# Closing stage of the pipelined kNN graph-conv plus Mamba kernel: finishing step generators before batch-norm aggregation

A Trainium2 kernel in Tile, reviewed for correctness before it was run.

## The reference

~~~python
import numpy as np
import jax
import jax.numpy as jnp
def _softmax(x, axis=-1):
    return jax.nn.softmax(x, axis=axis)
def _gelu(x):
    return jax.nn.gelu(x, approximate=True)
def _silu(x):
    return jax.nn.silu(x)
def _sigmoid(x):
    return jax.nn.sigmoid(x)
def _layernorm(x, axis=-1, eps=1e-5):
    m = jnp.mean(x, axis=axis, keepdims=True)
    v = jnp.var(x, axis=axis, keepdims=True)
    return (x - m) / jnp.sqrt(v + eps)
def _scatter_add(tgt, idx, src, axis=0):
    return tgt.at[idx].add(src)
def _segment_sum(src, seg, n):
    return jax.ops.segment_sum(src, seg, n)
kernel_name = 'mk_conv_seq_d2_conv_nchw96_de340c'
def setup_inputs(seed: int = 0):
    np.random.seed(seed)
    _w = jnp.asarray
    def _rec_inputs():
        import jax
        import jax.numpy as jnp
        _gk = jax.random.key(seed)
        x = -0.0001538 + 1 * jax.random.normal(jax.random.fold_in(_gk, 1), (16, 96, 64, 64), jnp.float32)
        return x
    x = _rec_inputs()
    def _L0_conv_setup():
        import jax, jax.numpy as jnp
        import numpy as np
        WS = 8
        K = 9
        BN_EPS = 1e-05
        def conv1x1(x, w, b):
            return jnp.einsum('bchw,oc->bohw', x, w) + b[None, :, None, None]
        def affine(x, s, t):
            return x * s[None, :, None, None] + t[None, :, None, None]
        def window_partition(x, ws):
            B, C, H, W = x.shape
            x = x.reshape(B, C, H // ws, ws, W // ws, ws)
            x = x.transpose(0, 2, 4, 1, 3, 5)
            return x.reshape(-1, C, ws, ws)
        def window_reverse(win, ws, B, H, W):
            C = win.shape[1]
            x = win.reshape(B, H // ws, W // ws, C, ws, ws)
            x = x.transpose(0, 3, 1, 4, 2, 5)
            return x.reshape(B, C, H, W)
        def knn_idx(nodes, k):
            nrm = jnp.maximum(jnp.linalg.norm(nodes, axis=-1, keepdims=True), 1e-12)
            xn = nodes / nrm
            sq = jnp.sum(xn * xn, axis=-1, keepdims=True)
            dist = sq - 2.0 * jnp.einsum('bnc,bmc->bnm', xn, xn) + sq.transpose(0, 2, 1)
            _, idx = jax.lax.top_k(-dist, k)
            return idx
        key = jax.random.key(seed)
        ks = jax.random.split(key, 16)
        B, C, H, W = (16, 96, 64, 64)
        O = 2 * C
        def bn(k1, k2, n):
            g = 1.0 + 0.1 * jax.random.normal(k1, (n,), jnp.float32)
            b = 0.1 * jax.random.normal(k2, (n,), jnp.float32)
            return (g, b)
        x = jax.random.normal(ks[0], (B, C, H, W), jnp.float32)
        fc1_w = 0.05 * jax.random.normal(ks[1], (C, C), jnp.float32)
        fc1_b = 0.02 * jax.random.normal(ks[2], (C,), jnp.float32)
        fc1_s, fc1_t = bn(ks[3], ks[4], C)
        ew = 0.05 * jax.random.normal(ks[5], (O, 2 * C), jnp.float32)
        eb = 0.02 * jax.random.normal(ks[6], (O,), jnp.float32)
        es, et = bn(ks[7], ks[8], O)
        fc2_w = 0.05 * jax.random.normal(ks[9], (C, O), jnp.float32)
        fc2_b = 0.02 * jax.random.normal(ks[10], (C,), jnp.float32)
        fc2_s, fc2_t = bn(ks[11], ks[12], C)
        return {'x': x, 'fc1_w': fc1_w, 'fc1_b': fc1_b, 'fc1_s': fc1_s, 'fc1_t': fc1_t, 'ew': ew, 'eb': eb, 'es': es, 'et': et, 'fc2_w': fc2_w, 'fc2_b': fc2_b, 'fc2_s': fc2_s, 'fc2_t': fc2_t}
    _L0_conv_all = _L0_conv_setup()
    _L0_conv_in = {k: v for k, v in _L0_conv_all.items() if k in ('fc1_w', 'fc1_b', 'fc1_s', 'fc1_t', 'ew', 'eb', 'es', 'et', 'fc2_w', 'fc2_b', 'fc2_s', 'fc2_t', )}
    del _L0_conv_all
    def _L1_conv_setup():
        import jax, jax.numpy as jnp
        import numpy as np
        B, C, H, W = (4, 96, 64, 64)
        NLAYERS, DSTATE, EXPAND, DCONV = (2, 16, 2, 4)
        DIN = EXPAND * C
        DTRANK = (C + 15) // 16
        EPS = 1e-05
        def _mamba_block(seq, ln_g, ln_b, in_w, conv_w, conv_b, xproj_w, dt_w, dt_b, A_log, Dp, out_w):
            L = seq.shape[1]
            mu = seq.mean(-1, keepdims=True)
            var = ((seq - mu) ** 2).mean(-1, keepdims=True)
            h = (seq - mu) * jax.lax.rsqrt(var + EPS) * ln_g + ln_b
            xz = h @ in_w
            xs, z = jnp.split(xz, 2, axis=-1)
            xp = jnp.pad(xs, ((0, 0), (DCONV - 1, 0), (0, 0)))
            xc = sum((conv_w[:, k] * xp[:, k:k + L, :] for k in range(DCONV))) + conv_b
            xc = jax.nn.silu(xc)
            dbl = xc @ xproj_w
            dt = dbl[..., :DTRANK]
            Bm = dbl[..., DTRANK:DTRANK + DSTATE]
            Cm = dbl[..., DTRANK + DSTATE:]
            delta = jax.nn.softplus(dt @ dt_w + dt_b)
            A = -jnp.exp(A_log)
            dA = jnp.exp(delta[..., None] * A)
            dBx = delta[..., None] * Bm[:, :, None, :] * xc[..., None]
            def comb(a, b):
                return (a[0] * b[0], b[0] * a[1] + b[1])
            hstates = jax.lax.associative_scan(comb, (dA, dBx), axis=1)[1]
            y = jnp.einsum('blds,bls->bld', hstates, Cm) + Dp * xc
            y = y * jax.nn.silu(z)
            return y @ out_w
        def _forward(x, ln_g, ln_b, in_w, conv_w, conv_b, xproj_w, dt_w, dt_b, A_log, Dp, out_w, gp_w, gp_b, fus_w, fus_b, bn_g, bn_b):
            b, c, h, w = x.shape
            L = h * w
            residual = x
            seq = x.reshape(b, c, L).transpose(0, 2, 1)
            for i in range(NLAYERS):
                seq = seq + _mamba_block(seq, ln_g[i], ln_b[i], in_w[i], conv_w[i], conv_b[i], xproj_w[i], dt_w[i], dt_b[i], A_log[i], Dp[i], out_w[i])
            mamba_out = seq.transpose(0, 2, 1).reshape(b, c, h, w)
            gp = jax.nn.relu(x.mean((2, 3)) @ gp_w.T + gp_b)
            gfull = jnp.broadcast_to(gp[:, :, None, None], (b, c, h, w))
            cat = jnp.concatenate([mamba_out, gfull], axis=1)
            out = jnp.einsum('oc,bchw->bohw', fus_w, cat) + fus_b[None, :, None, None]
            mu = out.mean((0, 2, 3))
            var = out.var((0, 2, 3))
            out = (out - mu[None, :, None, None]) * jax.lax.rsqrt(var + EPS)[None, :, None, None]
            out = out * bn_g[None, :, None, None] + bn_b[None, :, None, None]
            return out + residual
        key = jax.random.key(seed)
        ks = jax.random.split(key, 10)
        s = jnp.float32(0.02)
        f32 = jnp.float32
        inp = {'x': jax.random.normal(ks[0], (B, C, H, W), f32), 'ln_g': jnp.ones((NLAYERS, C), f32), 'ln_b': jnp.zeros((NLAYERS, C), f32), 'in_w': jax.random.normal(ks[1], (NLAYERS, C, 2 * DIN), f32) * s, 'conv_w': jax.random.normal(ks[2], (NLAYERS, DIN, DCONV), f32) * s, 'conv_b': jnp.zeros((NLAYERS, DIN), f32), 'xproj_w': jax.random.normal(ks[3], (NLAYERS, DIN, DTRANK + 2 * DSTATE), f32) * s, 'dt_w': jax.random.normal(ks[4], (NLAYERS, DTRANK, DIN), f32) * s, 'dt_b': jnp.full((NLAYERS, DIN), -4.6, f32), 'A_log': jnp.log(jnp.tile(jnp.arange(1, DSTATE + 1, dtype=f32)[None, None, :], (NLAYERS, DIN, 1))), 'Dp': jnp.ones((NLAYERS, DIN), f32), 'out_w': jax.random.normal(ks[5], (NLAYERS, DIN, C), f32) * s, 'gp_w': jax.random.normal(ks[6], (C, C), f32) * s, 'gp_b': jnp.zeros((C,), f32), 'fus_w': jax.random.normal(ks[7], (C, 2 * C), f32) * s, 'fus_b': jnp.zeros((C,), f32), 'bn_g': jnp.ones((C,), f32), 'bn_b': jnp.zeros((C,), f32)}
        return inp
    _L1_conv_all = _L1_conv_setup()
    _L1_conv_in = {k: v for k, v in _L1_conv_all.items() if k in ('ln_g', 'ln_b', 'in_w', 'conv_w', 'conv_b', 'xproj_w', 'dt_w', 'dt_b', 'A_log', 'Dp', 'out_w', 'gp_w', 'gp_b', 'fus_w', 'fus_b', 'bn_g', 'bn_b', )}
    del _L1_conv_all
    return {
        "x": x,
        "L0_conv_fc1_w": _L0_conv_in["fc1_w"],
        "L0_conv_fc1_b": _L0_conv_in["fc1_b"],
        "L0_conv_fc1_s": _L0_conv_in["fc1_s"],
        "L0_conv_fc1_t": _L0_conv_in["fc1_t"],
        "L0_conv_ew": _L0_conv_in["ew"],
        "L0_conv_eb": _L0_conv_in["eb"],
        "L0_conv_es": _L0_conv_in["es"],
        "L0_conv_et": _L0_conv_in["et"],
        "L0_conv_fc2_w": _L0_conv_in["fc2_w"],
        "L0_conv_fc2_b": _L0_conv_in["fc2_b"],
        "L0_conv_fc2_s": _L0_conv_in["fc2_s"],
        "L0_conv_fc2_t": _L0_conv_in["fc2_t"],
        "L1_conv_ln_g": _L1_conv_in["ln_g"],
        "L1_conv_ln_b": _L1_conv_in["ln_b"],
        "L1_conv_in_w": _L1_conv_in["in_w"],
        "L1_conv_conv_w": _L1_conv_in["conv_w"],
        "L1_conv_conv_b": _L1_conv_in["conv_b"],
        "L1_conv_xproj_w": _L1_conv_in["xproj_w"],
        "L1_conv_dt_w": _L1_conv_in["dt_w"],
        "L1_conv_dt_b": _L1_conv_in["dt_b"],
        "L1_conv_A_log": _L1_conv_in["A_log"],
        "L1_conv_Dp": _L1_conv_in["Dp"],
        "L1_conv_out_w": _L1_conv_in["out_w"],
        "L1_conv_gp_w": _L1_conv_in["gp_w"],
        "L1_conv_gp_b": _L1_conv_in["gp_b"],
        "L1_conv_fus_w": _L1_conv_in["fus_w"],
        "L1_conv_fus_b": _L1_conv_in["fus_b"],
        "L1_conv_bn_g": _L1_conv_in["bn_g"],
        "L1_conv_bn_b": _L1_conv_in["bn_b"],
    }
def reference(x, L0_conv_fc1_w, L0_conv_fc1_b, L0_conv_fc1_s, L0_conv_fc1_t, L0_conv_ew, L0_conv_eb, L0_conv_es, L0_conv_et, L0_conv_fc2_w, L0_conv_fc2_b, L0_conv_fc2_s, L0_conv_fc2_t, L1_conv_ln_g, L1_conv_ln_b, L1_conv_in_w, L1_conv_conv_w, L1_conv_conv_b, L1_conv_xproj_w, L1_conv_dt_w, L1_conv_dt_b, L1_conv_A_log, L1_conv_Dp, L1_conv_out_w, L1_conv_gp_w, L1_conv_gp_b, L1_conv_fus_w, L1_conv_fus_b, L1_conv_bn_g, L1_conv_bn_b):
    import jax
    import jax.numpy as jnp
    def _L0_conv_ref(x, fc1_w, fc1_b, fc1_s, fc1_t, ew, eb, es, et, fc2_w, fc2_b, fc2_s, fc2_t):
        import jax, jax.numpy as jnp
        import numpy as np
        WS = 8
        K = 9
        BN_EPS = 1e-05
        def conv1x1(x, w, b):
            return jnp.einsum('bchw,oc->bohw', x, w) + b[None, :, None, None]
        def affine(x, s, t):
            return x * s[None, :, None, None] + t[None, :, None, None]
        def window_partition(x, ws):
            B, C, H, W = x.shape
            x = x.reshape(B, C, H // ws, ws, W // ws, ws)
            x = x.transpose(0, 2, 4, 1, 3, 5)
            return x.reshape(-1, C, ws, ws)
        def window_reverse(win, ws, B, H, W):
            C = win.shape[1]
            x = win.reshape(B, H // ws, W // ws, C, ws, ws)
            x = x.transpose(0, 3, 1, 4, 2, 5)
            return x.reshape(B, C, H, W)
        def knn_idx(nodes, k):
            nrm = jnp.maximum(jnp.linalg.norm(nodes, axis=-1, keepdims=True), 1e-12)
            xn = nodes / nrm
            sq = jnp.sum(xn * xn, axis=-1, keepdims=True)
            dist = sq - 2.0 * jnp.einsum('bnc,bmc->bnm', xn, xn) + sq.transpose(0, 2, 1)
            _, idx = jax.lax.top_k(-dist, k)
            return idx
        B, C, H, W = x.shape
        tmp = x
        y = affine(conv1x1(x, fc1_w, fc1_b), fc1_s, fc1_t)
        win = window_partition(y, WS)
        Bw = win.shape[0]
        nodes = win.reshape(Bw, C, WS * WS).transpose(0, 2, 1)
        idx = jax.lax.stop_gradient(knn_idx(nodes, K))
        x_j = jax.vmap(lambda n, i: n[i])(nodes, idx)
        x_i = nodes[:, :, None, :]
        feat = jnp.concatenate([jnp.broadcast_to(x_i, x_j.shape), x_j - x_i], axis=-1)
        h = jnp.einsum('bnkc,oc->bnko', feat, ew) + eb
        h = h * es + et
        h = jax.nn.gelu(h, approximate=False)
        h = jnp.max(h, axis=2)
        O = h.shape[-1]
        win_out = h.transpose(0, 2, 1).reshape(Bw, O, WS, WS)
        y = window_reverse(win_out, WS, B, H, W)
        y = affine(conv1x1(y, fc2_w, fc2_b), fc2_s, fc2_t)
        return y + tmp
    def _L1_conv_ref(x, ln_g, ln_b, in_w, conv_w, conv_b, xproj_w, dt_w, dt_b, A_log, Dp, out_w, gp_w, gp_b, fus_w, fus_b, bn_g, bn_b):
        import jax, jax.numpy as jnp
        import numpy as np
        B, C, H, W = (4, 96, 64, 64)
        NLAYERS, DSTATE, EXPAND, DCONV = (2, 16, 2, 4)
        DIN = EXPAND * C
        DTRANK = (C + 15) // 16
        EPS = 1e-05
        def _mamba_block(seq, ln_g, ln_b, in_w, conv_w, conv_b, xproj_w, dt_w, dt_b, A_log, Dp, out_w):
            L = seq.shape[1]
            mu = seq.mean(-1, keepdims=True)
            var = ((seq - mu) ** 2).mean(-1, keepdims=True)
            h = (seq - mu) * jax.lax.rsqrt(var + EPS) * ln_g + ln_b
            xz = h @ in_w
            xs, z = jnp.split(xz, 2, axis=-1)
            xp = jnp.pad(xs, ((0, 0), (DCONV - 1, 0), (0, 0)))
            xc = sum((conv_w[:, k] * xp[:, k:k + L, :] for k in range(DCONV))) + conv_b
            xc = jax.nn.silu(xc)
            dbl = xc @ xproj_w
            dt = dbl[..., :DTRANK]
            Bm = dbl[..., DTRANK:DTRANK + DSTATE]
            Cm = dbl[..., DTRANK + DSTATE:]
            delta = jax.nn.softplus(dt @ dt_w + dt_b)
            A = -jnp.exp(A_log)
            dA = jnp.exp(delta[..., None] * A)
            dBx = delta[..., None] * Bm[:, :, None, :] * xc[..., None]
            def comb(a, b):
                return (a[0] * b[0], b[0] * a[1] + b[1])
            hstates = jax.lax.associative_scan(comb, (dA, dBx), axis=1)[1]
            y = jnp.einsum('blds,bls->bld', hstates, Cm) + Dp * xc
            y = y * jax.nn.silu(z)
            return y @ out_w
        def _forward(x, ln_g, ln_b, in_w, conv_w, conv_b, xproj_w, dt_w, dt_b, A_log, Dp, out_w, gp_w, gp_b, fus_w, fus_b, bn_g, bn_b):
            b, c, h, w = x.shape
            L = h * w
            residual = x
            seq = x.reshape(b, c, L).transpose(0, 2, 1)
            for i in range(NLAYERS):
                seq = seq + _mamba_block(seq, ln_g[i], ln_b[i], in_w[i], conv_w[i], conv_b[i], xproj_w[i], dt_w[i], dt_b[i], A_log[i], Dp[i], out_w[i])
            mamba_out = seq.transpose(0, 2, 1).reshape(b, c, h, w)
            gp = jax.nn.relu(x.mean((2, 3)) @ gp_w.T + gp_b)
            gfull = jnp.broadcast_to(gp[:, :, None, None], (b, c, h, w))
            cat = jnp.concatenate([mamba_out, gfull], axis=1)
            out = jnp.einsum('oc,bchw->bohw', fus_w, cat) + fus_b[None, :, None, None]
            mu = out.mean((0, 2, 3))
            var = out.var((0, 2, 3))
            out = (out - mu[None, :, None, None]) * jax.lax.rsqrt(var + EPS)[None, :, None, None]
            out = out * bn_g[None, :, None, None] + bn_b[None, :, None, None]
            return out + residual
        return _forward(x, ln_g, ln_b, in_w, conv_w, conv_b, xproj_w, dt_w, dt_b, A_log, Dp, out_w, gp_w, gp_b, fus_w, fus_b, bn_g, bn_b)
    def _gn(v, G=32, eps=1e-5):
        B_, C_, H_, W_ = v.shape
        g = v.reshape(B_, G, C_ // G, H_, W_)
        m = jnp.mean(g, axis=(2, 3, 4), keepdims=True)
        s = jnp.var(g, axis=(2, 3, 4), keepdims=True)
        return ((g - m) / jnp.sqrt(s + eps)).reshape(v.shape)
    def _ln_c(v, eps=1e-6):
        m = jnp.mean(v, axis=1, keepdims=True)
        s = jnp.var(v, axis=1, keepdims=True)
        return (v - m) / jnp.sqrt(s + eps)
    def _ln_t(v, eps=1e-5):
        m = jnp.mean(v, axis=-1, keepdims=True)
        s = jnp.var(v, axis=-1, keepdims=True)
        return (v - m) / jnp.sqrt(s + eps)
    def _to_tokens(v):
        B_, C_, H_, W_ = v.shape
        return v.reshape(B_, C_, H_ * W_).transpose(0, 2, 1)
    def _from_tokens(t, like):
        B_, C_, H_, W_ = like.shape
        return t.transpose(0, 2, 1).reshape(B_, C_, H_, W_)
    x = _L0_conv_ref(x, L0_conv_fc1_w, L0_conv_fc1_b, L0_conv_fc1_s, L0_conv_fc1_t, L0_conv_ew, L0_conv_eb, L0_conv_es, L0_conv_et, L0_conv_fc2_w, L0_conv_fc2_b, L0_conv_fc2_s, L0_conv_fc2_t)
    x = _L1_conv_ref(x, L1_conv_ln_g, L1_conv_ln_b, L1_conv_in_w, L1_conv_conv_w, L1_conv_conv_b, L1_conv_xproj_w, L1_conv_dt_w, L1_conv_dt_b, L1_conv_A_log, L1_conv_Dp, L1_conv_out_w, L1_conv_gp_w, L1_conv_gp_b, L1_conv_fus_w, L1_conv_fus_b, L1_conv_bn_g, L1_conv_bn_b)
    return x
~~~

## The kernel before

This version read memory that it had not written, or went out of bounds:

~~~text
RuntimeError: Attempt to read data for sbuf tensor stats_278 (id: 74) accessed memory that's partially uninitialized
~~~

~~~python
from collections import deque
from contextlib import ExitStack
from functools import partial
import concourse.bass as bass
import concourse.tile as tile
from concourse import mybir
from concourse.masks import make_identity
from concourse._compat import with_exitstack
F32 = mybir.dt.float32
U16 = mybir.dt.uint16
AF = mybir.ActivationFunctionType
ALU = mybir.AluOpType
AX = mybir.AxisListType
PSUM = bass.MemoryType.PSUM
DRAM = bass.MemoryType.DRAM
@with_exitstack
def tile_conv_knn_mamba(ctx: ExitStack, tc: tile.TileContext, w: dict, out: bass.AP):
    nc = tc.nc
    x = w["x"]
    NB, C, H, W = x.shape
    L = H * W
    WS = 8
    NN = WS * WS
    K = 9
    KO = K - 1
    NQ = H // WS
    NW = W // WS
    NP = NW // 2
    Q = 512
    QH = Q // 2
    QJ = Q // 128
    O = w["L0_conv_ew"].shape[1]
    NS = w["L1_conv_A_log"].shape[2]
    R = w["L1_conv_dt_w"].shape[1]
    D = w["L1_conv_dt_w"].shape[2]
    NL = w["L1_conv_ln_g"].shape[0]
    NT = w["L1_conv_conv_w"].shape[1]
    HALO = NT - 1
    CB = 64
    NB3 = D // CB
    NPR = NS // 2
    EPS = 1e-5
    assert C == 96 and O == 2 * C and D == 2 * C and WS * W == Q and D == 128 + CB and NN == CB
    const = ctx.enter_context(tc.tile_pool(name="const", bufs=1))
    dram1 = ctx.enter_context(tc.tile_pool(name="dram1", bufs=1, space=DRAM))
    dram = ctx.enter_context(tc.tile_pool(name="dram", bufs=3, space=DRAM))
    ident = const.tile([128, 128], F32, name="ident")
    make_identity(nc, ident)
    cmat = const.tile([C, C], F32, name="cmat")
    nc.vector.tensor_scalar(cmat, ident[:C, :C], -1.0 / C, None, ALU.add)
    node = const.tile([NN, 1], F32, name="node")
    nc.gpsimd.iota(node, pattern=[[0, 1]], base=0, channel_multiplier=1, allow_small_or_imprecise_dtypes=True)
    neg1 = const.tile([128, 1], F32, name="neg1")
    nc.vector.memset(neg1, -1.0)
    eps_t = const.tile([128, 1], F32, name="eps_t")
    nc.vector.memset(eps_t, EPS)
    NOH = 2
    ohs = []
    for i in range(NOH):
        oh = const.tile([128, 2, NN, KO], F32, name=f"oh{i}")
        for j in range(2):
            nc.vector.tensor_copy(
                oh[NN:128, j], ident[NN:128, NN:128].unsqueeze(2).to_broadcast([NN, NN, KO])
            )
        ohs.append(oh)
    NHS = 2
    own = const.tile([NN + 1, NN], F32, name="own")
    nc.vector.memset(own, -0.5)
    nc.vector.tensor_copy(own[:NN], ident[:NN, :NN])
    hss = []
    for i in range(NHS):
        hs = const.tile([NN + 1, NW, NN], F32, name=f"hs{i}")
        nc.vector.tensor_scalar(hs[:NN], ident[:NN, :NN].unsqueeze(1).to_broadcast([NN, NW, NN]), -1e30, None, ALU.mult)
        hss.append(hs)
    def load(name, shape, src):
        t = const.tile(shape, F32, name=name)
        nc.sync.dma_start(out=t, in_=src)
        return t
    def column(name, key, n=1):
        src = w[key].rearrange("(n p o) -> p n o", n=n, o=1)
        return load(name, [C, n, 1], src)
    def compact(name, src):
        t = const.tile([128, 2], F32, name=name)
        src = src.rearrange("(p o) -> p o", o=1)
        nc.sync.dma_start(out=t[:, 0:1], in_=src[:128])
        for h in range(2):
            nc.sync.dma_start(out=t[h * CB : (h + 1) * CB, 1:2], in_=src[128:])
        return t
    def rows(name, src, n):
        t = const.tile([128, 3, n], F32, name=name)
        nc.vector.memset(t, 0.0)
        nc.sync.dma_start(out=t[:, 0, :], in_=src[:128])
        for h in range(2):
            nc.sync.dma_start(out=t[h * CB : (h + 1) * CB, 1 + h, :], in_=src[128:])
        return t
    fc1T = load("fc1T", [C, C], w["L0_conv_fc1_w"])
    fc1_b, fc1_s, fc1_t = (column(f"fc1_{k}", f"L0_conv_fc1_{k}") for k in "bst")
    ewT = load("ewT", [C, 2, O], w["L0_conv_ew"].rearrange("(j p) o -> p j o", p=C))
    e_b, e_s, e_t = (compact(f"e{k}", w[f"L0_conv_e{k}"]) for k in "bst")
    fc2T = rows("fc2T", w["L0_conv_fc2_w"], C)
    fc2_b, fc2_s, fc2_t = (column(f"fc2_{k}", f"L0_conv_fc2_{k}") for k in "bst")
    srow = load("fc2_srow", [128, C], w["L0_conv_fc2_s"].unsqueeze(0).to_broadcast([128, C]))
    nc.vector.tensor_tensor(fc2T, fc2T, srow.unsqueeze(1).to_broadcast([128, 3, C]), ALU.mult)
    for bb, ss, tt in ((fc1_b, fc1_s, fc1_t), (e_b, e_s, e_t), (fc2_b, fc2_s, fc2_t)):
        nc.vector.tensor_tensor(bb, bb, ss, ALU.mult)
        nc.vector.tensor_tensor(bb, bb, tt, ALU.add)
    ewd = const.tile([C, O], F32, name="ewd")
    nc.vector.tensor_tensor(ewd, ewT[:, 0, :], ewT[:, 1, :], ALU.subtract)
    ew1 = ewT[:, 0, :]
    ew2 = ewT[:, 1, :]
    dup = ident.rearrange("p (h c) -> p h c", h=2)
    fold = const.tile([128, CB], F32, name="fold")
    nc.vector.tensor_tensor(fold, dup[:, 0], dup[:, 1], ALU.add)
    bsel = const.tile([R + 2 * NS + 1, NPR, 128], F32, name="bsel")
    nc.vector.tensor_copy(
        bsel.rearrange("k p (h c) -> k (p h) c", h=2),
        ident[: R + 2 * NS + 1, R : R + NS].unsqueeze(2).to_broadcast([R + 2 * NS + 1, NS, CB]),
    )
    ones_c = const.tile([C, 1], F32, name="ones_c")
    nc.vector.memset(ones_c, 1.0)
    mhalf = const.tile([128, QJ], F32, name="mhalf")
    nc.vector.memset(mhalf, -0.5)
    NHN = 2
    hns = []
    for i in range(NHN):
        t = const.tile([C + 1, HALO + Q], F32, name=f"hn{i}")
        nc.vector.memset(t, 1.0)
        hns.append(t)
    dbls = []
    for i in range(2):
        t = const.tile([R + 2 * NS + 1, Q], F32, name=f"dbl{i}")
        nc.vector.memset(t, 1.0)
        dbls.append(t)
    conv_in, z_in, conv_b, xproj, dt_w, a_neg, dp_diag, out_w = ([] for _ in range(8))
    with tc.tile_pool(name="setup", bufs=2) as sp, tc.tile_pool(name="setup_ps", bufs=2, space=PSUM) as spp:
        for i in range(NL):
            iw = sp.tile([C, 2 * D], F32, tag="iw", name=f"in_w{i}")
            nc.sync.dma_start(out=iw, in_=w["L1_conv_in_w"][i])
            g = sp.tile([C, 1], F32, tag="g", name=f"g{i}")
            nc.sync.dma_start(out=g, in_=w["L1_conv_ln_g"][i].rearrange("(p o) -> p o", o=1))
            lb = sp.tile([C, C + 1], F32, tag="lb", name=f"lb{i}")
            nc.vector.memset(lb, 0.0)
            nc.sync.dma_start(out=lb[:, C : C + 1], in_=w["L1_conv_ln_b"][i].rearrange("(p o) -> p o", o=1))
            gw = sp.tile([C, 2 * D], F32, tag="gw", name=f"gw{i}")
            nc.vector.tensor_scalar(gw, iw, g, None, ALU.mult)
            cm = sp.tile([C, C + 1], F32, tag="cm", name=f"cm{i}")
            nc.vector.memset(cm, 0.0)
            nc.vector.tensor_copy(cm[:, :C], cmat)
            pb = spp.tile([C + 1, 2 * D], F32, tag="pb", name=f"pb{i}")
            nc.tensor.matmul(pb, lhsT=cm, rhs=gw, start=True, stop=False)
            nc.tensor.matmul(pb, lhsT=lb, rhs=iw, start=False, stop=True)
            wz = const.tile([C + 1, D], F32, name=f"z_in{i}")
            nc.vector.tensor_copy(wz, pb[:, D:])
            z_in.append(wz)
            cw = sp.tile([C + 1, NT, D], F32, tag="cw", name=f"cw{i}")
            nc.sync.dma_start(
                out=cw.rearrange("p k d -> p (k d)"),
                in_=w["L1_conv_conv_w"][i].rearrange("k d -> (k d)").unsqueeze(0).to_broadcast([C + 1, NT * D]),
            )
            wc = const.tile([C + 1, NT, D], F32, name=f"conv_in{i}")
            nc.vector.tensor_tensor(wc, cw, pb[:, :D].unsqueeze(1).to_broadcast([C + 1, NT, D]), ALU.mult)
            conv_in.append(wc)
            conv_b.append(compact(f"conv_b{i}", w["L1_conv_conv_b"][i]))
            xproj.append(rows(f"xproj{i}", w["L1_conv_xproj_w"][i], R + 2 * NS))
            out_w.append(rows(f"out_w{i}", w["L1_conv_out_w"][i], C))
            dw = const.tile([R + 2 * NS + 1, D], F32, name=f"dt_w{i}")
            nc.vector.memset(dw, 0.0)
            nc.sync.dma_start(out=dw[:R], in_=w["L1_conv_dt_w"][i])
            nc.sync.dma_start(out=dw[R + 2 * NS :], in_=w["L1_conv_dt_b"][i].rearrange("(o d) -> o d", o=1))
            dt_w.append(dw)
            an = const.tile([128, NB3, NPR], F32, name=f"a{i}")
            for k in range(NB3):
                for h in range(2):
                    nc.sync.dma_start(
                        out=an[h * CB : (h + 1) * CB, k, :],
                        in_=w["L1_conv_A_log"][i].rearrange("(k c) (n h) -> h k c n", c=CB, h=2)[h, k],
                    )
            nc.scalar.activation(an, an, AF.Exp)
            nc.vector.tensor_scalar(an, an, -1.0, None, ALU.mult)
            a_neg.append(an)
            dp = compact(f"dp{i}", w["L1_conv_Dp"][i])
            dd = const.tile([128, 2, 128], F32, name=f"dp_diag{i}")
            for j in range(2):
                nc.vector.tensor_scalar(dd[:, j, :], ident, dp[:, j : j + 1], None, ALU.mult)
            dp_diag.append(dd)
    gpT = load("gpT", [C, C], w["L1_conv_gp_w"])
    gp_b = column("gp_b", "L1_conv_gp_b")
    fusT = load("fusT", [C, 2, C], w["L1_conv_fus_w"].rearrange("(j p) o -> p j o", p=C))
    fus_b = column("fus_b", "L1_conv_fus_b")
    bn_g = column("bn_g", "L1_conv_bn_g")
    bn_b = column("bn_b", "L1_conv_bn_b")
    stats = const.tile([C, NB * NQ, nc.vector.BN_STATS_DIM], F32, name="stats")
    x1_d = [dram1.tile([C, L], F32, name=f"x1_d{b}") for b in range(NB)]
    o_d = [dram1.tile([C, L], F32, name=f"o_d{b}") for b in range(NB)]
    main = ExitStack()
    pr = main.enter_context(tc.tile_pool(name="ring", bufs=2))
    pb = main.enter_context(tc.tile_pool(name="ps_b", bufs=1, space=PSUM))
    pd = main.enter_context(tc.tile_pool(name="ps_d", bufs=3, space=PSUM))
    py = main.enter_context(tc.tile_pool(name="ps_y", bufs=1, space=PSUM))
    pm = main.enter_context(tc.tile_pool(name="ps_m", bufs=2, space=PSUM))
    seqs = {}
    between = deque()
    later = []
    NDA = 12
    TABLE = object()
    means = {}
    gcs = {}
    NSEQ = 13
    def half(h):
        return slice(h * CB, (h + 1) * CB)
    closing, opening = [], []
    def apart(products, use):
        closing.append((products, use))
    def close_steps():
        while closing:
            products, use = closing.pop(0)
            opening.append(partial(use, products()))
    def open_steps():
        while opening:
            opening.pop(0)()
    def by_pixel(src, name):
        ps = pm.tile([128, QJ], F32, tag="mm", name=name)
        for j in range(QJ):
            nc.tensor.matmul(
                ps[:, j : j + 1],
                lhsT=src.rearrange("c (p j) -> c j p", j=QJ)[:, j, :],
                rhs=ones_c,
                start=True,
                stop=True,
            )
        return ps
    nodes_of = {}
    chosen_of = {}
    def nearest(b, q):
        nm = f"{b}_{q}"
        xr = pr.tile([C, Q], F32, tag="seq", name=f"x_{nm}", bufs=NSEQ)
        seqs[b, q] = xr
        nc.sync.dma_start(out=xr, in_=x[b].rearrange("c h w -> c (h w)")[:, bass.ts(q, Q)])
        yield
        yield
        pf = pm.tile([C, Q], F32, tag="mm", name=f"pf_{nm}")
        nc.tensor.matmul(pf, lhsT=fc1T, rhs=xr, start=True, stop=True)
        y = pr.tile([C, Q], F32, tag="y0", name=f"y_{nm}")
        nodes_of[b, q] = y
        nc.scalar.activation(
            y.rearrange("p (w r c) -> p r w c", w=NW, r=WS),
            pf.rearrange("p (r w c) -> p r w c", r=WS, w=NW),
            AF.Identity,
            bias=fc1_b[:, 0, :],
            scale=fc1_s[:, 0, :],
        )
        yield
        sq = pr.tile([C, Q], F32, tag="sq", name=f"sq_{nm}")
        nc.gpsimd.tensor_tensor(sq, y, y, ALU.mult)
        yield
        r4 = pr.tile([128, 2, QJ], F32, tag="r4", name=f"r4_{nm}")
        def clamped(ps):
            nc.vector.tensor_scalar(r4[:, 0], ps, 1e-24, None, ALU.max)
            nc.vector.tensor_copy(r4[:, 1], ps)
        apart(partial(by_pixel, sq, f"ss_{nm}"), clamped)
        yield
        nc.gpsimd.tensor_tensor(r4[:, 0], r4[:, 0], mhalf, ALU.pow)
        nc.gpsimd.tensor_tensor(r4[:, 1], r4[:, 1], r4[:, 0], ALU.mult)
        nc.gpsimd.tensor_tensor(r4[:, 1], r4[:, 1], r4[:, 0], ALU.mult)
        yield
        r4_d = dram.tile([2, Q], F32, tag="r4_d", name=f"r4d_{nm}")
        nc.sync.dma_start(out=r4_d.rearrange("t (p j) -> p t j", j=QJ), in_=r4[:, 0:2])
        rn = pr.tile([C, Q], F32, tag="rs", name=f"rn_{nm}")
        nc.sync.dma_start(out=rn, in_=r4_d[0:1, :].to_broadcast([C, Q]))
        hs = hss[(b * NQ + q) % NHS]
        nc.sync.dma_start(out=hs[NN : NN + 1].rearrange("o w j -> o (w j)"), in_=r4_d[1:2, :])
        yield
        yield
        yield
        xn = pr.tile([C, Q], F32, tag="xn", name=f"xn_{nm}", bufs=1)
        nc.gpsimd.tensor_tensor(xn, y, rn, ALU.mult)
        yield
        sc = pm.tile([128, NP, NN], F32, tag="mm", name=f"sc_{nm}")
        hs4 = hs.rearrange("k (p h) j -> k p h j", h=2)
        for h in range(2):
            nc.tensor.matmul(sc[half(h)], lhsT=own, rhs=hs4[:, :, h, :], start=True, stop=False)
            for p in range(NP):
                nodes = xn[:, bass.ts(2 * p + h, NN)]
                nc.tensor.matmul(sc[half(h), p, :], lhsT=nodes, rhs=nodes, start=False, stop=(p == NP - 1))
        scs = pr.tile([128, NP, NN], F32, tag="scs", name=f"scs_{nm}", bufs=1)
        nc.scalar.copy(scs, sc)
        yield
        idx = pr.tile([128, NP, KO], U16, tag="idx", name=f"idx_{nm}")
        for p in range(NP):
            m1 = pr.tile([128, KO], F32, tag="m1", name=f"m1_{nm}_{p}")
            nc.vector.max(m1, scs[:, p, :])
            nc.vector.max_index(idx[:, p, :], m1, scs[:, p, :])
            if p % 2:
                yield
        idx_d = dram.tile([NP, 128, KO], U16, tag="idx_d", name=f"idxd_{nm}")
        nc.sync.dma_start(out=idx_d.rearrange("p i k -> i p k"), in_=idx)
        chosen_of[b, q] = idx_d
    def edges(b, q):
        nm = f"{b}_{q}"
        y = nodes_of.pop((b, q))
        idx_d = chosen_of.pop((b, q))
        hqa = pr.tile([128, Q], F32, tag="hqa", name=f"hqa_{nm}", bufs=1)
        hqb = pr.tile([128, QH], F32, tag="hqb", name=f"hqb_{nm}", bufs=1)
        hqa4 = hqa.rearrange("p (r w c) -> p w r c", r=WS, w=NW)
        hqb4 = hqb.rearrange("p (r w c) -> p w r c", r=WS, w=NP)
        for hf in range(2):
            idb = pr.tile([NN, NP, NN * KO], U16, tag="idb", name=f"idb_{nm}_{hf}", bufs=1)
            nc.sync.dma_start(
                out=idb.rearrange("j w n -> j (w n)"),
                in_=idx_d.rearrange("(s p) i k -> s (p i k)", s=2)[hf : hf + 1].to_broadcast([NN, NP * NN * KO]),
            )
            yield
            yield
            vus = []
            for p in range(2):
                oh = ohs[p]
                used = pr.tile([NN, 1], F32, tag="used", name=f"used_{nm}_{hf}_{p}")
                nc.vector.tensor_scalar(
                    oh[0:NN].rearrange("j w i k -> j w (i k)"),
                    idb[:, 2 * p : 2 * p + 2, :],
                    node,
                    0.0,
                    ALU.is_equal,
                    ALU.add,
                    accum_out=used,
                )
                pv = pm.tile([128, 2, O], F32, tag="mm", name=f"pv_{nm}_{hf}_{p}")
                for h in range(2):
                    nodes = y[:, bass.ts(4 * hf + 2 * p + h, NN)]
                    nc.tensor.matmul(pv[0:NN, h, :], lhsT=nodes, rhs=ew2, start=True, stop=True)
                    nc.tensor.matmul(pv[NN:128, h, :], lhsT=nodes, rhs=ewd, start=True, stop=True)
                vu = pr.tile([128, 2, O], F32, tag="vu", name=f"vu_{nm}_{hf}_{p}")
                nc.scalar.copy(vu, pv)
                vus.append(vu)
                yield
            for p in range(2):
                ohw = [ohs[p][:, h].rearrange("j i k -> j (i k)") for h in range(2)]
                for part in range(3):
                    t = pm.tile([128, Q], F32, tag="mm", name=f"t_{nm}_{hf}_{p}_{part}")
                    if part < 2:
                        nc.tensor.matmul(t, lhsT=vus[p][:, part, :128], rhs=ohw[part], start=True, stop=True)
                    else:
                        for h in range(2):
                            nc.tensor.matmul(
                                t[half(h)], lhsT=vus[p][:, h, 128:], rhs=ohw[h], start=True, stop=True
                            )
                    g = pr.tile([128, Q], F32, tag="da", name=f"g_{nm}_{hf}_{p}_{part}", bufs=NDA)
                    j = part // 2
                    nc.scalar.activation(g, t, AF.Gelu, bias=e_b[:, j : j + 1], scale=e_s[:, j : j + 1])
                    w2 = 2 * hf + p
                    later.append(
                        partial(
                            nc.vector.tensor_reduce,
                            hqb4[:, w2] if part == 2 else hqa4[:, 2 * w2 + part],
                            g.rearrange("p (r c k) -> p r c k", r=WS, k=KO),
                            AX.X,
                            ALU.max,
                        )
                    )
                if p == 0:
                    yield TABLE
            if hf == 0:
                t = pm.tile([128, Q], F32, tag="mm", name=f"ta_{nm}")
                nc.tensor.matmul(t, lhsT=ew1[:, :128], rhs=y, start=True, stop=True)
                sa = pr.tile([128, Q], F32, tag="sa", name=f"sa_{nm}", bufs=1)
                nc.scalar.activation(
                    sa.rearrange("p (r w c) -> p r w c", r=WS, w=NW),
                    t.rearrange("p (w r c) -> p r w c", r=WS, w=NW),
                    AF.Gelu,
                    bias=e_b[:, 0:1],
                    scale=e_s[:, 0:1],
                )
                t = pm.tile([128, QH], F32, tag="mm", name=f"tb_{nm}")
                y4 = y.rearrange("c (p h i) -> c h p i", h=2, i=NN)
                for h in range(2):
                    nc.tensor.matmul(t[half(h)], lhsT=ew1[:, 128:], rhs=y4[:, h], start=True, stop=True)
                sb = pr.tile([128, QH], F32, tag="sb", name=f"sb_{nm}", bufs=1)
                nc.scalar.activation(
                    sb.rearrange("p (r w c) -> p r w c", r=WS, w=NP),
                    t.rearrange("p (w r c) -> p r w c", r=WS, w=NP),
                    AF.Gelu,
                    bias=e_b[:, 1:2],
                    scale=e_s[:, 1:2],
                )
            nc.scalar.preload_act_table_set("natural_log_exp_and_others")
            yield
            if hf == 0:
                yield
                yield
        yield
        yield
        nc.vector.tensor_tensor(hqa, hqa, sa, ALU.max)
        nc.vector.tensor_tensor(hqb, hqb, sb, ALU.max)
        yield
        xr = seqs[b, q]
        def product():
            pf = pm.tile([C, Q], F32, tag="mm", name=f"pf2_{nm}")
            nc.tensor.matmul(pf, lhsT=fc2T[:, 0, :], rhs=hqa, start=True, stop=False)
            pf4 = pf.rearrange("o (r p h c) -> o h r p c", r=WS, h=2, c=WS)
            for h in range(2):
                nc.tensor.matmul(
                    pf4[:, h],
                    lhsT=fc2T[:, 1 + h, :],
                    rhs=hqb.rearrange("k (r p c) -> k r p c", r=WS, c=WS),
                    start=False,
                    stop=(h == 1),
                )
            return pf
        apart(product, lambda pf: nc.vector.scalar_tensor_tensor(xr, pf, fc2_b[:, 0, :], xr, ALU.add, ALU.add))
        yield
        nc.sync.dma_start(out=x1_d[b][:, bass.ts(q, Q)], in_=xr)
        if q == 0:
            means[b] = pr.tile([C, NQ], F32, tag="mean", name=f"mean_{b}")
        nc.vector.reduce_sum(means[b][:, q : q + 1], xr, AX.X)
        yield
    def pooled(b):
        mean = pr.tile([C, 1], F32, tag="mean1", name=f"mean1_{b}")
        nc.vector.reduce_sum(mean, means.pop(b), AX.X)
        yield
        pg = pm.tile([C, 1], F32, tag="mm", name=f"pg_{b}")
        nc.tensor.matmul(pg, lhsT=gpT, rhs=mean, start=True, stop=True)
        yield
        gp = pr.tile([C, 1], F32, tag="gp", name=f"gp_{b}")
        nc.scalar.activation(gp, pg, AF.Relu, bias=gp_b[:, 0, :], scale=1.0 / L)
        yield
        gc = pr.tile([C, 1], F32, tag="gc", name=f"gc_{b}")
        def product():
            ps = pm.tile([C, 1], F32, tag="mm", name=f"pg2_{b}")
            nc.tensor.matmul(ps, lhsT=fusT[:, 1, :], rhs=gp, start=True, stop=True)
            return ps
        apart(product, lambda ps: nc.vector.tensor_tensor(gc, ps, fus_b[:, 0, :], ALU.add))
        yield
        gcs[b] = gc
    items = [(b, i, k) for b in range(NB) for i in range(NL) for k in range(NQ)]
    NI = len(items)
    made = {}
    def norm(n):
        b, i, k = items[n]
        nm = f"{b}_{i}_{k}"
        seq = seqs[b, k]
        hn = hns[n % NHN]
        if k == 0:
            nc.gpsimd.memset(hn[:, :HALO], 0.0)
        else:
            nc.gpsimd.tensor_copy(hn[:, :HALO], hns[(n - 1) % NHN][:, Q:])
        pc = pm.tile([C, Q], F32, tag="mm", name=f"pc_{nm}")
        nc.tensor.matmul(pc, lhsT=cmat, rhs=seq, start=True, stop=True)
        sq = pr.tile([C, Q], F32, tag="sq", name=f"sqv_{nm}")
        nc.scalar.activation(sq, pc, AF.Square)
        yield
        v4 = pr.tile([128, QJ], F32, tag="v4", name=f"v4_{nm}")
        apart(
            partial(by_pixel, sq, f"pvar_{nm}"),
            lambda ps: nc.vector.tensor_scalar(v4, ps, 1.0 / C, EPS, ALU.mult, ALU.add),
        )
        yield
        nc.gpsimd.tensor_tensor(v4, v4, mhalf, ALU.pow)
        yield
        rs_d = dram.tile([128, QJ], F32, tag="rs_d", name=f"rsd_{nm}")
        nc.sync.dma_start(out=rs_d, in_=v4)
        rs = pr.tile([C, Q], F32, tag="rs", name=f"rs_{nm}")
        nc.sync.dma_start(out=rs, in_=rs_d.rearrange("p j -> (p j)").unsqueeze(0).to_broadcast([C, Q]))
        yield
        yield
        nc.gpsimd.tensor_tensor(hn[:C, HALO:], seq, rs, ALU.mult)
    def prelude(n):
        b, i, k = items[n]
        nm = f"{b}_{i}_{k}"
        hn = hns[n % NHN]
        xc = pr.tile([128, Q + QH], F32, tag="xc", name=f"xc_{nm}")
        z = pr.tile([128, Q + QH], F32, tag="z", name=f"z_{nm}", bufs=3)
        def project(wt, taps, part, out, bias):
            ps = pm.tile([128, QH if part else Q], F32, tag="mm", name=f"pj{part}_{nm}_{taps}")
            for t in range(taps):
                off = HALO + 1 - taps + t
                if part == 0:
                    nc.tensor.matmul(
                        ps, lhsT=wt[:, t, :128], rhs=hn[:, off : off + Q], start=(t == 0), stop=(t == taps - 1)
                    )
                    continue
                for h in range(2):
                    nc.tensor.matmul(
                        ps[half(h)],
                        lhsT=wt[:, t, 128:],
                        rhs=hn[:, off + h * QH : off + (h + 1) * QH],
                        start=(t == 0),
                        stop=(t == taps - 1),
                    )
            nc.scalar.activation(out[:, Q:] if part else out[:, :Q], ps, AF.Silu, bias=bias)
        project(conv_in[i], NT, 0, xc, conv_b[i][:, 0:1])
        yield TABLE
        project(conv_in[i], NT, 1, xc, conv_b[i][:, 1:2])
        for part in range(2):
            project(z_in[i].unsqueeze(1), 1, part, z, 0.0)
        nc.scalar.preload_act_table_set("natural_log_exp_and_others")
        yield
        yield
        dbl = dbls[n % 2]
        ps = pm.tile([R + 2 * NS, Q], F32, tag="mm", name=f"pd_{nm}")
        nc.tensor.matmul(ps, lhsT=xproj[i][:, 0, :], rhs=xc[:, :Q], start=True, stop=False)
        for h in range(2):
            nc.tensor.matmul(
                ps[:, bass.ts(h, QH)], lhsT=xproj[i][:, 1 + h, :], rhs=xc[:, Q:], start=False, stop=(h == 1)
            )
        nc.scalar.copy(dbl[: R + 2 * NS], ps)
        yield
        c_d = dram.tile([NS, Q], F32, tag="c_d", name=f"cd_{nm}")
        nc.sync.dma_start(out=c_d, in_=dbl[R + NS : R + 2 * NS, :])
        e = pr.tile([128, Q + QH], F32, tag="e", name=f"e_{nm}", bufs=1)
        rl = pr.tile([128, Q + QH], F32, tag="rl", name=f"rl_{nm}", bufs=1)
        va = pm.tile([128, Q], F32, tag="mm", name=f"pdta_{nm}")
        nc.tensor.matmul(va, lhsT=dt_w[i][:, :128], rhs=dbl, start=True, stop=True)
        vb = pm.tile([128, QH], F32, tag="mm", name=f"pdtb_{nm}")
        for h in range(2):
            nc.tensor.matmul(
                vb[half(h)], lhsT=dt_w[i][:, 128:], rhs=dbl[:, bass.ts(h, QH)], start=True, stop=True
            )
        for v, cols in ((va, slice(0, Q)), (vb, slice(Q, Q + QH))):
            nc.scalar.activation(e[:, cols], v, AF.Abs)
            nc.scalar.activation(rl[:, cols], v, AF.Relu)
        nc.scalar.activation(e, e, AF.Exp, scale=-1.0)
        s1 = pr.tile([128, Q + QH], F32, tag="s1", name=f"s1_{nm}", bufs=1)
        nc.scalar.activation(s1, e, AF.Identity, bias=1.0)
        ln = pr.tile([128, Q + QH], F32, tag="ln", name=f"ln_{nm}", bufs=1)
        nc.scalar.activation(ln, s1, AF.Ln)
        nc.scalar.activation(s1, s1, AF.Identity, bias=neg1)
        yield
        nc.gpsimd.tensor_tensor(e, e, s1, ALU.subtract)
        nc.gpsimd.tensor_tensor(ln, ln, e, ALU.add)
        yield
        nc.gpsimd.tensor_tensor(ln, ln, rl, ALU.add)
        nc.gpsimd.tensor_tensor(s1, ln, xc, ALU.mult)
        yield
        pairs = []
        for what, src in (("delta", ln), ("u", s1)):
            t = pr.tile([128, NB3, Q], F32, tag=what, name=f"{what}_{nm}")
            for h in range(2):
                for k in range(2):
                    nc.sync.dma_start(out=t[half(h), k, :], in_=src[half(k), :Q])
                for k in range(2):
                    nc.sync.dma_start(out=t[half(h), 2, bass.ts(k, QH)], in_=src[half(k), Q:])
            pairs.append(t)
        made[n] = (xc, z, dbl, c_d, *pairs)
    def chosen(n, p):
        b, i, k = items[n]
        nm = f"{b}_{i}_{k}_{p}"
        _, _, _, c_d, delta, _ = made[n]
        ct = pr.tile([128, Q], F32, tag="ct", name=f"ct_{nm}", bufs=4)
        for h in range(2):
            nc.sync.dma_start(out=ct[half(h)], in_=c_d[2 * p + h : 2 * p + h + 1, :].to_broadcast([CB, Q]))
        das = []
        for c in range(NB3):
            da = pr.tile([128, Q], F32, tag="da", name=f"da_{nm}_{c}", bufs=NDA)
            nc.scalar.activation(da, delta[:, c, :], AF.Exp, scale=a_neg[i][:, c, p : p + 1])
            das.append(da)
        return ct, das
    def bcast(n, p):
        bt = pb.tile([128, Q], F32, tag="bt", name=f"bt_{n}_{p}")
        nc.tensor.matmul(bt, lhsT=bsel[:, p, :], rhs=made[n][2], start=True, stop=True)
        return bt
    def times_b(n, p, c, bt):
        db = pd.tile([128, Q], F32, tag="db", name=f"db_{n}_{p}_{c}")
        nc.vector.tensor_tensor(db, made[n][5][:, c, :], bt, ALU.mult)
        return db
    def folded(n, p, hb, y):
        i = items[n][1]
        xc = made[n][0]
        if p == 3:
            nc.tensor.matmul(y[0], lhsT=dp_diag[i][:, 0, :], rhs=xc[:, :Q], start=False, stop=False)
            nc.tensor.matmul(y[1], lhsT=dp_diag[i][:, 1, :], rhs=xc[:, Q:], start=False, stop=False)
        for h in range(2):
            nc.tensor.matmul(y[0][half(h)], lhsT=fold, rhs=hb[:, h, :], start=(p == 0), stop=(p == NPR - 1))
        for h in range(2):
            nc.tensor.matmul(
                y[1][half(h)], lhsT=fold, rhs=hb[:, 2, bass.ts(h, QH)], start=(p == 0), stop=(p == NPR - 1)
            )
    def gate(n, y):
        z = made[n][1]
        nc.vector.tensor_tensor(z[:, :Q], z[:, :Q], y[0], ALU.mult)
        nc.vector.tensor_tensor(z[:, Q:], z[:, Q:], y[1], ALU.mult)
    def tail(n):
        b, i, k = items[n]
        nm = f"{b}_{i}_{k}"
        seq = seqs[b, k]
        z = made[n][1]
        def product():
            po = pm.tile([C, Q], F32, tag="mm", name=f"pow_{nm}")
            nc.tensor.matmul(po, lhsT=out_w[i][:, 0, :], rhs=z[:, :Q], start=True, stop=False)
            for h in range(2):
                nc.tensor.matmul(
                    po[:, bass.ts(h, QH)], lhsT=out_w[i][:, 1 + h, :], rhs=z[:, Q:], start=False, stop=(h == 1)
                )
            return po
        apart(product, lambda po: nc.vector.tensor_tensor(seq, seq, po, ALU.add))
        del made[n]
        if i == NL - 1:
            yield
            yield
            yield
            po = pm.tile([C, Q], F32, tag="mm", name=f"po_{nm}")
            nc.tensor.matmul(po, lhsT=fusT[:, 0, :], rhs=seq, start=True, stop=True)
            o = pr.tile([C, Q], F32, tag="o", name=f"o_{nm}", bufs=1)
            nc.scalar.activation(o, po, AF.Identity, bias=gcs[b])
            yield
            nc.vector.bn_stats(stats[:, b * NQ + k, :], o)
            nc.sync.dma_start(out=o_d[b][:, bass.ts(k, Q)], in_=o)
    def drain(*several):
        several = list(several)
        while several:
            open_steps()
            several = [g for g in several if next(g, several) is not several]
            close_steps()
            while later:
                later.pop(0)()
        open_steps()
    main.enter_context(tc.manual_schedule())
    drain(nearest(0, 0))
    for q in range(NQ):
        drain(*([nearest(0, q + 1)] if q + 1 < NQ else []), edges(0, q))
    for n in range(3):
        drain(norm(n))
        if n < 2:
            drain(prelude(n))
    AHEAD = 2
    order = [(n, p) for n in range(NI) for p in range(NPR)]
    coming = deque(order)
    soon = {}
    def ahead():
        if coming:
            t = coming.popleft()
            soon[t] = chosen(*t)
    for _ in range(AHEAD):
        ahead()
    bt = bcast(*order[0])
    first = times_b(*order[0], 0, bt)
    going = []
    held = False
    state = y = behind = None
    near_row = NQ
    edge_row = NQ
    for m, (n, p) in enumerate(order):
        b, i, k = items[n]
        nm = f"{b}_{i}_{k}"
        after = order[m + 1] if m + 1 < len(order) else None
        if n % 2 == 1 and p == 5 and near_row < NB * NQ:
            going.append(nearest(*divmod(near_row, NQ)))
            near_row += 1
        if n > 1 and n % 2 == 1 and p == 6 and edge_row < NB * NQ:
            going.append(edges(*divmod(edge_row, NQ)))
            edge_row += 1
        between.extend(later)
        later.clear()
        if p == 0 and k == 0:
            state = pr.tile([128, NPR, NB3], F32, tag="state", name=f"state_{nm}")
        if p == 0 and i == 0 and k == 4:
            going.append(pooled(b))
        if p == 7 and n + 3 < NI:
            going.insert(0, norm(n + 3))
        if p == 5 and n + 2 < NI:
            going.insert(0, prelude(n + 2))
        ct, das = soon.pop((n, p))
        dbs = [first, times_b(n, p, 1, bt), times_b(n, p, 2, bt)]
        if after is not None:
            bt = bcast(*after)
        if p == 0 and behind is not None:
            folded(*behind, y)
        hb = pr.tile([128, NB3, Q], F32, tag="hb", name=f"hb_{nm}_{p}", bufs=3)
        for c in range(NB3):
            if c == 1:
                if p == 1 and n:
                    gate(n - 1, y)
                if p == 4 and n:
                    going.append(tail(n - 1))
                open_steps()
                if not held:
                    ahead()
                held = False
                still = []
                for steps in going:
                    step = next(steps, going)
                    held = held or step is TABLE
                    if step is not going:
                        still.append(steps)
                going = still
                close_steps()
            if c == 2 and after is not None:
                first = times_b(*after, 0, bt)
            nc.vector.tensor_tensor_scan(
                hb[:, c, :], das[c], dbs[c], state[:, p, c : c + 1] if k else 0.0, ALU.mult, ALU.add
            )
            if between and p not in (0, 1):
                between.popleft()()
        if p and behind is not None:
            if p == 1:
                y = [
                    py.tile([128, Q], F32, tag="ya", name=f"ya_{nm}"),
                    py.tile([128, QH], F32, tag="yb", name=f"yb_{nm}"),
                ]
            folded(*behind, y)
        if k + 1 < NQ:
            nc.gpsimd.tensor_copy(state[:, p, :].unsqueeze(2), hb[:, :, Q - 1 : Q])
        nc.gpsimd.tensor_tensor(hb, hb, ct.unsqueeze(1).to_broadcast([128, NB3, Q]), ALU.mult)
        behind = (n, p, hb)
        while not held and len(soon) < AHEAD and coming:
            ahead()
    folded(*behind, y)
    gate(NI - 1, y)
    drain(tail(NI - 1))
    main.close()
    mv = const.tile([C, nc.vector.BN_AGGR_DIM], F32, name="mv")
    nc.vector.bn_aggr(mv, stats.rearrange("p n s -> p (n s)"))
    gain = const.tile([C, 1], F32, name="gain")
    nc.scalar.activation(gain, mv[:, 1:2], AF.Sqrt, bias=eps_t[:C])
    nc.vector.reciprocal(gain, gain)
    nc.vector.tensor_tensor(gain, gain, bn_g[:, 0, :], ALU.mult)
    shift = const.tile([C, 1], F32, name="shift")
    nc.vector.tensor_tensor(shift, mv[:, 0:1], gain, ALU.mult)
    nc.vector.tensor_tensor(shift, bn_b[:, 0, :], shift, ALU.subtract)
    F = L // 2
    with tc.tile_pool(name="bn", bufs=3) as pn:
        for b in range(NB):
            for h in range(2):
                cols = bass.ts(h, F)
                o = pn.tile([C, F], F32, tag="o", name=f"bo_{b}_{h}")
                nc.sync.dma_start(out=o, in_=o_d[b][:, cols])
                r = pn.tile([C, F], F32, tag="r", name=f"br_{b}_{h}")
                nc.sync.dma_start(out=r, in_=x1_d[b][:, cols])
                nc.scalar.activation(o, o, AF.Identity, bias=shift, scale=gain)
                nc.vector.tensor_tensor(o, o, r, ALU.add)
                nc.scalar.dma_start(out=out[b].rearrange("c h w -> c (h w)")[:, cols], in_=o)
_SWAPPED = ("L1_conv_conv_w",)
_TRANSPOSED = ("L0_conv_fc1_w", "L0_conv_ew", "L0_conv_fc2_w", "L1_conv_gp_w", "L1_conv_fus_w")
def kernel(**inputs):
    import numpy as np
    import concourse.bacc as bacc
    from concourse.bass_utils import run_bass_kernel_spmd
    nc = bacc.Bacc("TRN2", target_bir_lowering=False, num_devices=1)
    arrays, aps = {}, {}
    for name, a in inputs.items():
        a = np.asarray(a)
        a = np.swapaxes(a, 1, 2) if name in _SWAPPED else a.T if name in _TRANSPOSED else a
        a = np.ascontiguousarray(a)
        arrays[f"in_{name}"] = a
        aps[name] = nc.dram_tensor(f"in_{name}", a.shape, mybir.dt.from_np(a.dtype), kind="ExternalInput").ap()
    out = nc.dram_tensor("out", arrays["in_x"].shape, F32, kind="ExternalOutput").ap()
    with tile.TileContext(nc) as tc:
        tile_conv_knn_mamba(tc, aps, out)
    r = run_bass_kernel_spmd(nc, [arrays], core_ids=[0])
    return r.results[0]["out"]
~~~

## The change

Around the selective scan, the kernel interleaves the graph-conv rows, the layer norms, the projections and the output tails as step generators, each advanced once per state pair `p`. After the last state pair it folds and gates the final chunk, runs the generators that are still in `going` together with the last `tail`, and closes the pools. Every chunk's batch-norm statistics and its slice of `o_d` are then in place. `bn_aggr` combines the statistics, and a last pass applies gain, shift and the residual.

~~~diff
--- before.py
+++ after.py
@@ -704,9 +704,9 @@
         while not held and len(soon) < AHEAD and coming:
             ahead()
     folded(*behind, y)
     gate(NI - 1, y)
-    drain(tail(NI - 1))
+    drain(*going, tail(NI - 1))
     main.close()
     mv = const.tile([C, nc.vector.BN_AGGR_DIM], F32, name="mv")
     nc.vector.bn_aggr(mv, stats.rearrange("p n s -> p (n s)"))
     gain = const.tile([C, 1], F32, name="gain")
~~~

## The check

The check is the build for the chip, then a run in the instruction-level simulator with its race detector on. The run must end, and the outputs must be finite and agree with the reference within bounds. The ways it can end:

A. it passes
B. a data race: two accesses to the same memory (SBUF, PSUM or DRAM) that nothing orders, a PSUM bank conflict among them
C. a semaphore race: a wait that different increments can meet, or an increment or clear that is not ordered with a wait and can change what the wait sees
D. deadlock or hang: instructions wait on each other for ever, whether the build finds the cycle, the simulator stops, or the run times out
E. NaN or inf turns up in an output or on the way
F. wrong values: finite, but they differ from the reference by more than the check allows
G. a read of memory that was never written or still holds another tile's data, or an access out of bounds
H. the build refuses the kernel: no space, an operand or instruction that the hardware rules do not allow, or a check of the builder such as low-precision accumulation
I. the chip stops the program with an error

## The review, before the run

**What the earlier error says.** `stats` has NB·NQ = 128 slots. The only writer is `nc.vector.bn_stats(stats[:, b * NQ + k, :], o)` in `tail`, and the only reader is `bn_aggr`. A second-layer tail has four yields, so it needs five steps. `tail(n-1)` joins `going` at `p == 4`, before that trip's `c == 1` stepping, so its steps fall at p = 4, 5, 6, 7 and p = 0 of the next item. With NI = 256, `tail(254)` joins at n = 255 and gets four steps. It stops after the `o` activation, without `bn_stats` or the `o_d` store. Every earlier tail gets its fifth step. Exactly one slot was missing, which matches "partially uninitialized".

**What is left in `going` at the end.**
- The last `nearest` starts at n = 239 and takes 14 steps.
- The last `edges` starts at n = 241 and takes 20 steps, ending at n = 244, p = 1.
- `norm(255)` starts at n = 252, and `prelude(255)` ends at n = 254, p = 4.
- `pooled(15)` starts at n = 244.
- Only `tail(254)` remains, and `going = still` keeps it.

**The new drain.** In round 1, `tail(254)` emits `bn_stats` and its store and ends; `tail(255)` queues its product. In round 2, `open_steps` adds that product to `seq`. The fusion matmul comes two rounds later, then the last statistics. The sentinel `several` is rebound only after the comprehension finishes, so the exhaustion test holds.

**Slots and deadlock.** `o` has `bufs=1`. The reads of `o` for 254 are emitted before `o` for 255 is written. `bn_stats` waits only for an activation emitted at p = 7. No cycle appears. PSUM tags use 1 + 3 + 2 + 2 = 8 banks.

**Program order that only a value comparison would catch.**
- `norm(16b+7)` first reads its row at n = 16b+4, p = 7. The graph-conv update of that row is opened at n = 16b+4, p = 0. This is in time.
- `pooled(b)` is stepped at n = 16b+4, p = 0, after `edges` in the same list, so it follows the last `means` write.
- The deferred max reductions queued at p = 2 and 3 are popped at p = 3 and 4; `hqa` is consumed at p = 6.
- The halo copy reads `hns[(n - 1) % NHN]`, which was completed at p = 4, three trips earlier.
- `dbls` alternates, and its last read precedes the overwrite two items later.
- The state copy precedes the in-place `hb` multiply.

**Mathematics.**
- The score `x_i·x_j - 0.5·sq_j` with -1e30 on the diagonal gives the eight non-self neighbours. The self edge is `gelu(ew1·y)`, joined by max.
- `ewd` is `ew1 - ew2`, as the concatenated features require.
- Layer-norm centring is folded into `cm`, and its bias into the ones row. The halo is zero at `k == 0`, including that row.
- Softplus is relu(v) + log(1 + exp(-|v|)) with a rounding correction.
- `fold`, `bsel` and `a_neg` all use state 2p + h.
- In `folded`, the start flag is set only at p = 0 on each partition half, and the `dp_diag` product comes later without it. By the Trainium skill's "PSUM — Partial Sum Buffer" page, a starting matmul clears only its own bank and quadrants, so the sums survive.

**After the pools close.** `gain` and `shift` implement population batch norm. `x1_d` holds the residual from before the scan. Every `o_d` column now has a writer, and the reads depend on DRAM tiles that Tile tracks. SBUF reuse by the `bn` pool must also wait for the added `o` store, through the ordinary release.

**Least trusted place.** No earlier run reached the final comparison, so the values carry the risk. A near tie at the eighth neighbour can select another node, and the ScalarE functions are approximate. The main loop did reach `bn_aggr` without an uninitialised read, which argues against missing producers.

Chances: A 0.87, B 0.03, C 0.01, D 0.01, E 0.01, F 0.04, G 0.02, H 0.01, I 0.00.

Forecast: A.

## The result

The version passed the check. It also gave the right result on a Trainium2 chip.

## Why

**The earlier run locates the hole.** The version before stopped with "sbuf tensor stats_278 (id: 74) accessed memory that's partially uninitialized". The writer of `stats` is `nc.vector.bn_stats(stats[:, b * NQ + k, :], o)` at the end of `tail`, and its reader is `bn_aggr`. The two versions differ in one line, and the later one passes.

**The count.** A second-layer `tail` has four yields, so it needs five steps. `going.append(tail(n - 1))` runs at `p == 4`, just before the stepping loop of that trip. The steps therefore fall at p = 4, 5, 6, 7 and at p = 0 of the next item. NI is 16·2·8 = 256, so `tail(254)` joins in the last item, n = 255, and has no next item. It stops after the `o` activation. Item 254 is b = 15, i = 1, k = 6, so slot 15·8 + 6 = 126 stayed empty. Columns 3072 to 3583 of `o_d[15]` stayed unwritten too.

**What the new line does.** `drain(*going, tail(NI - 1))` resumes the live generator. In round 1 `tail(254)` takes its fifth step and ends, and `tail(255)` queues its product. Round 2 adds that product to `seq` through `open_steps`. Round 4 emits the fusion matmul and the activation, and round 5 emits `bn_stats` and the store. The other generators have ended by then: the last `edges` at n = 244, `norm(255)` at n = 253 and `prelude(255)` at n = 254.

**The single `o` slot.** `o` has `bufs=1`. The reads of `o` for 254 are written in round 1, and the write of `o` for 255 in round 4, so the slot's holder comes first in the code. Two drains with `drain(tail(NI - 1))` first would reverse this. The activation into `o` for 255 would then stand before the `bn_stats` of 254 and wait for it. That `bn_stats` would queue on VectorE behind the `bn_stats` of 255, which waits for the activation. If the written order is kept, this is a cycle (not run).

**A patch at the symptom.** Clearing `stats` to zero would have silenced the reported read. One of the 128 groups would still be missing from the statistics, and the final pass would still read the unwritten columns of `o_d[15]` (not run).

**The tight places of the main loop.** For b ≥ 1 the row update for k = 7 opens at n = 16b+4, p = 0, and `norm(16b+7)` first reads the row at p = 7 of the same item. `norm` takes six steps from p = 7 and ends at p = 4, one trip before the matching `prelude` starts at p = 5. `gate(n - 1, y)` stands before the new `ya` and `yb` tiles, whose pool has one buffer.

The ring of 13 `seq` slots also holds. A row with k ≥ 5 takes the slot of row (b-1, k-5). At k = 5 that slot's last reader is at n = 16b-7, and the new load comes at n = 16b-5. With 12 slots, row 12 would be loaded at n = 9, p = 5, before row 0's fusion matmul at n = 9, p = 7 is written (not run; whether that closes into a deadlock was not worked out).

**Not settled.** No printed figure shows the error against its bound, nor how close the eighth and ninth neighbours come. The correct values are known only from the pass and the reported chip run, on the inputs used.

## On a chip

The DRAM round trips (`r4_d`, `rs_d`, `c_d`, `idx_d`, `x1_d`, `o_d`) need semaphores to order them, and the check's race detector, which covers DRAM, reported no race: the Trainium skill's "DMA: Bandwidth & Descriptors" page says that a shared queue does not order a read after an earlier write and only the completion semaphore does. The simulator pass leaves open whether the chip's arithmetic picks the same neighbours at a near tie; no page or line shown settles that. The reported chip run gave the right result, which covers the near ties for the inputs used; one right run would not by itself show that accesses are ordered.

## The review in hindsight

The forecast was A and the result is A. The deciding step was "`tail(254)` joins at n = 255 and gets four steps": counting the yields against the remaining trips gave exactly one missing producer. The list under "What is left in `going` at the end" then showed that the new drain resumes that generator and nothing half-finished besides. Noting that the `o_d` store was missing as well, not only the statistics named in the error, was right too.

One gap is real, though harmless here. "No cycle appears" rested on the `o` slot alone; the 13-slot `seq` ring, where one slot fewer puts a load before its slot's last reader, was not counted. The earlier run had already built and reached `bn_aggr` with the same main loop, which covers that ring.

## What to carry to other kernels

When work is spread over generators advanced once per trip, count each generator's steps against the trips left after it joins; the last one or two may still be live when the loop ends. Finish the live ones at the exit instead of patching the buffer that the error names, because the same unfinished step may owe other writes, as it owed `o_d` here. When finishing them, check that tiles from a one-slot pool are read before the next one is written in code order.
